# A change to a kernel

A Trainium2 kernel in raw Bass. Each change is traced through the code before it is run; then its result is given, and at the end why.

## The inputs

From the reference program:

~~~python
kernel_name = 'mk_gnn_preln_d2_gnn_r32_e39a25'
~~~

The reference program's inputs, by name, type and shape:

~~~text
x: float32 [3125, 128]
src: int32 [103125]
dst: int32 [103125]
edge_attr_64: float32 [103125, 64]
L0_gnn_W1: float32 [128, 256]
L0_gnn_a_src1: float32 [256]
L0_gnn_a_dst1: float32 [256]
L0_gnn_b1: float32 [256]
L0_gnn_W2: float32 [256, 128]
L0_gnn_a_src2: float32 [128]
L0_gnn_a_dst2: float32 [128]
L0_gnn_b2: float32 [128]
L1_gnn_W: float32 [128, 128]
L1_gnn_att_src: float32 [128]
L1_gnn_att_dst: float32 [128]
L1_gnn_bias: float32 [128]
L1_gnn_We: float32 [64, 128]
L1_gnn_be: float32 [128]
~~~

## The kernel

This version passes the check below. Parts that the changes do not touch are left out, as marked.

~~~python
from contextlib import ExitStack
import concourse.bass as bass
from concourse import mybir
def gat_stack_kernel(nc, x, edges, W1, a_src1, a_dst1, b1, W2, a_src2, a_dst2, b2,
                     W3, a_src3, a_dst3, b3, out):
    fp32, bf16 = mybir.dt.float32, mybir.dt.bfloat16
    i32, u8 = mybir.dt.int32, mybir.dt.uint8
    ALU, ACT, AX = mybir.AluOpType, mybir.ActivationFunctionType, mybir.AxisListType
    MAX_OVER_PARTITIONS = bass.bass_isa.ReduceOp.max
    N, D = x.shape
    E = edges.shape[0]
    H1 = W1.shape[1]
    KH = H1 // 128
    P = 125
    T = N // P
    WQ = 5
    NW = N // WQ
    WC = T * WQ
    WG = NW // P
    TW = P // WQ
    SLOTS = 256
    REAL = SLOTS - WQ
    KC = SLOTS // 128
    EP = E // P
    SAMPLE = 33
    NS = EP // SAMPLE
    CAP = 254
    CT = 5
    NC = T // CT
    CD = CT * P
    CW = CD // WQ
    RING = 5
    HW = D + 1
    AW = D + 2
    EX = EP + T
    U = 10
    EPS, SLOPE = 1e-5, 0.2
    SPAN_LIMIT = 110.0
    MAGIC = 12582912.0
# ... lines 40 to 43 left out
    rest_d = nc.dram_tensor("count_rest", (P, T, N), fp32).ap()
    ctx = ExitStack()
    with ctx:
        def sb(name, shape, dt=fp32):
            return ctx.enter_context(nc.sbuf_tensor(name, shape, dt))
        def sem(name):
            return ctx.enter_context(nc.semaphore(name))
        C = sb("C", [P, NW * WC], u8)
        C4 = C[:, :].rearrange("p (w t q) -> p w t q", t=T, q=WQ)
        xr = sb("xr", [P, T, D])
        hA = sb("hA", [P, T, HW])
        hB = sb("hB", [128, T * HW])
        hB3 = hB[0:P, :].rearrange("p (t f) -> p t f", f=HW)
        iota_t = hB[:, 0:P * TW * KC // 2].bitcast(bf16).rearrange("p (c n) -> p c n", c=P)
        scratch = sb("scratch", [128, 2 * P * TW * KC])
# ... lines 59 to 75 left out
        b2r = sb("b2r", [P, D])
        b3r = sb("b3r", [P, D])
# ... lines 78 to 95 left out
        ab = [sb(f"ab{L}", [P, T, 2]) for L in range(3)]
# ... lines 97 to 100 left out
        a_neg = sb("a_neg", [P, T])
        a_leak = sb("a_leak", [P, T])
        b_low = sb("b_low", [P, T])
        a_top = sb("a_top", [P, 1])
        is_fast = sb("is_fast", [P, 3])
        b_cut = sb("b_cut", [P, T])
        b_rest = sb("b_rest", [P, T])
        shift = sb("shift", [P, 1])
        floor = sb("floor", [P, T])
        row_fast = sb("row_fast", [P, T])
        back_fast = sb("back_fast", [P, T])
        mu = sb("mu", [P, CT])
        e_top = sb("e_top", [P, CT])
        m_top = sb("m_top", [P, CT])
        uv = sb("uv", [P, 2, CT])
        back = sb("back", [P, CT])
        kappa = sb("kappa", [P, T])
        zk = sb("zk", [P, 3, CT])
        rz = sb("rz", [P, CT])
# ... lines 120 to 122 left out
        before = sc_b[0:P, 0:NS * NW].rearrange("p (k w) -> p k w", k=NS)
        NSL = WG * SLOTS
        def slot_plane(i):
            return scratch[0:P, i * NSL:(i + 1) * NSL].rearrange("p (g e) -> p g e", g=WG)
        k_hi, k_lo, k_dl, k_ok, k_in = (slot_plane(i) for i in range(5))
        OH = P * TW * KC
# ... lines 129 to 131 left out
        g_at = 6 * EX
# ... lines 133 to 136 left out
        ringA = [scratch[0:P, i * CD:(i + 1) * CD] for i in range(RING)]
        ringB = [scratch[0:P, (RING + i) * CD:(RING + i + 1) * CD] for i in range(RING)]
        at = 2 * RING * CD
# ... lines 140 to 142 left out
        raw = scratch[0:P, at:at + CT * HW].rearrange("p (t f) -> p t f", f=HW)
        at += CT * HW
        agg = scratch[0:P, at:at + CT * D].rearrange("p (t f) -> p t f", f=D)
        at += CT * D
        gn = scratch[0:P, at:at + CT * D].rearrange("p (t f) -> p t f", f=D)
        at += CT * D
        featT = scratch[0:D, at:at + CD]
        at += CD
        h1T = scratch[:, at:at + KH * CD].rearrange("p (k n) -> p k n", k=KH)
        assert at + KH * CD <= 2 * OH and g_at + 1280 + U * 3 * P <= 2 * OH and NS * NW <= 4 * OH
        ps = ctx.enter_context(nc.psum_tensor("ps", [128, 8 * 512], fp32))
        def tiles(at, n=CT, width=P, rows=P):
            return ps[0:rows, at:at + 128 * n].rearrange("p (t c) -> p t c", c=128)[:, :, 0:width]
        def acc_at(t):
            return 512 * (t // 3) + HW * (t % 3)
        ROWU, ROWV, WORK = 1024, 1024 + 128 * CT, 2560
        def new_at(t):
            return WORK + 512 * (t // 3) + AW * (t % 3)
        acc3 = [ps[0:P, 0:3 * HW].rearrange("p (t f) -> p t f", f=HW),
# ... lines 162 to 166 left out
        HALF = [(0, (TW + 1) // 2, 0), ((TW + 1) // 2, TW, 2048)]
# ... lines 168 to 189 left out
        hots_ok = sem("hots_ok")
        half_ok = [sem("half0_ok"), sem("half1_ok")]
        half_out = [sem("half0_out"), sem("half1_out")]
        ones_col = sem("ones_col")
# ... lines 194 to 201 left out
        counts_done = sem("counts_done")
# ... lines 203 to 206 left out
        g0_ready = sem("g0_ready")
# ... lines 208 to 216 left out
        fast_ready = sem("fast_ready")
        back_ready = sem("back_ready")
        kappa_ready = sem("kappa_ready")
        raw_ready = sem("raw_ready")
        raw_used = sem("raw_used")
        z_lin = sem("z_lin")
        ext_ready = sem("ext_ready")
        extg_ready = sem("extg_ready")
        scal_lin = sem("scal_lin")
        scal_ready = sem("scal_ready")
        e_ready = sem("e_ready")
        mx_done = [sem(f"mx_done{L}") for L in range(3)]
        p_ready = sem("p_ready")
        pe_done = sem("pe_done")
        top_done = sem("top_done")
        top_T = sem("top_T")
        top_max = sem("top_max")
        m_lin = sem("m_lin")
        uv_ready = sem("uv_ready")
        rows_ready = sem("rows_ready")
        rz_ready = sem("rz_ready")
        feat_T = sem("feat_T")
# ... lines 239 to 243 left out
        res_lin = sem("res_lin")
        x2_ready = sem("x2_ready")
        g_ready = sem("g_ready")
        y_ready = sem("y_ready")
        out_done = sem("out_done")
        rest_in = sem("rest_in")
        rest_e = sem("rest_e")
        rest_mx = sem("rest_mx")
        rest_p = sem("rest_p")
        rest_pe = sem("rest_pe")
        N_WEIGHTS, N_CONSTS = 15, 6
        TOPS_IN = [17, 12, 16]
        TOP_PE = [18, 13, 17]
        M_AT = [(19, 20, 20, 21), (15, 16, 17, 18), (18, 19, 20, 21)]
        ROWS_PE = [22, 20, 22]
        Z_AT = (4, 5, 6)
        STATS = (11, 12)
        POST_PE = [(8, 11, 14), (16, None, 20), (None, None, None)]
        POST_ACT = [(13, 16, 19), (18, 21, 24), (None, None, None)]
        LAYERS = 3
        h_of = [hA[:, :, :], hB3, hA[:, :, :]]
        new_of = [hB3, hA[:, :, :], None]
        def step_no(L, c, s):
            return (L * NC + c) * T + s
        block = ctx.enter_context(nc.Block())
        @block.sync
        def _(sp):
            sp.dma_start(edge_sb[:, :, :], edges.rearrange("(p k) c -> p k c", p=P)).then_inc(edges_in, 16)
            sp.dma_start(xr[:, :, :], x_v).then_inc(x_in, 16)
            sp.dma_start(w1[:, :], W1).then_inc(weights_in, 16)
            sp.dma_start(w2[:, :, 0:D], W2.rearrange("(k p) f -> p k f", p=128)).then_inc(weights_in, 16)
            sp.dma_start(w3[:, 0:D], W3).then_inc(weights_in, 16)
            for k in range(KH):
                sp.dma_start(b1c[:, k:k + 1], b1[128 * k:128 * (k + 1)].unsqueeze(1)).then_inc(weights_in, 16)
            for i, a in enumerate((a_src1, a_dst1)):
                for k in range(KH):
                    sp.dma_start(av1[:, k, i:i + 1], a[128 * k:128 * (k + 1)].unsqueeze(1)).then_inc(weights_in, 16)
            for v, pair in ((av2, (a_src2, a_dst2)), (av3, (a_src3, a_dst3))):
                for i, a in enumerate(pair):
                    sp.dma_start(v[:, i:i + 1], a.unsqueeze(1)).then_inc(weights_in, 16)
            sp.dma_start(b2r[:, :], b2.unsqueeze(0).broadcast_to([P, D])).then_inc(weights_in, 16)
            sp.dma_start(b3r[:, :], b3.unsqueeze(0).broadcast_to([P, D])).then_inc(weights_in, 16)
            sp.wait_ge(flag_ok, 1)
            with sp.If(sp.value_load(general[0:1, 0:1], min_val=0, max_val=1)):
                with sp.Fori(0, P) as b:
                    first = sp.snap(b * WQ * WQ)
                    sp.wait_ge(gen_plane, b + 1)
                    sp.dma_start(rest_d[:, :, bass.ds(first, WQ * WQ)],
                                 g_plane.rearrange("p (t d) -> p t d", t=T)).then_inc(gen_stored, 16)
            def rest_loads(L, c):
                with sp.If(sp.value_load(general[0:1, 0:1], min_val=0, max_val=1)):
                    sp.wait_ge(gen_stored, 16 * P)
                    with sp.Fori(0, T) as s:
                        tile, first = sp.snap(s + 0), sp.snap(c * CD)
                        sp.wait_ge(rest_pe, step_no(L, c, s))
                        sp.wait_ge(counts_done, 1)
                        sp.dma_start(rest_sb, rest_d[:, bass.ds(tile, 1), bass.ds(first, CD)].rearrange(
                            "p t d -> p (t d)")).then_inc(rest_in, 16)
            def store(c):
                sp.wait_ge(y_ready, c + 1)
                sp.dma_start(out_v[:, bass.ds(c * CT, CT), :], xr[:, bass.ds(c * CT, CT), :]).then_inc(out_done, 16)
            for L in range(LAYERS - 1):
                with sp.Fori(0, NC) as c:
                    rest_loads(L, c)
            for c in range(NC):
                if c:
                    store(c - 1)
                rest_loads(LAYERS - 1, c)
            store(NC - 1)
            sp.wait_ge(out_done, 16 * NC)
        @block.gpsimd
        def _(pool):
# ... lines 316 to 322 left out
            g.memset(ident[:, :], 1.0).then_inc(consts, 1)
            pool.wait_ge(consts, 4)
            g.affine_select(out=ident[:, :], in_=ident[:, :], compare_op=ALU.is_equal, fill=0.0, base=0,
                            pattern=[[-1, 128]], channel_multiplier=1).then_inc(consts, 1)
            g.memset(neghalf[:, :], -0.5).then_inc(consts, 1)
            g.iota(iota_t, [[1, P], [0, TW * KC]], 0, channel_multiplier=0,
                   allow_small_or_imprecise_dtypes=True).then_inc(iota_ready, 1)
            pool.wait_ge(consts, N_CONSTS)
            pool.wait_ge(starts_ok, 1)
            for i in range(WG):
                g.indirect_dma_start(gathered[:, i, 0:2 * REAL], None, edges,
                                     bass.IndirectOffsetOnAxis(ap=start_i[:, i:i + 1], axis=0)
                                     ).then_inc(gather_in, 16)
            def norm_scalars(var, mean, r, nb, half, n):
                g.tensor_scalar(r, var, EPS, None, ALU.add).then_inc(ln_pool, 1)
                pool.wait_ge(ln_pool, n + 1)
                g.tensor_tensor(r, r, half, ALU.pow).then_inc(ln_pool, 1)
                g.tensor_scalar(nb, mean, -1.0, None, ALU.mult).then_inc(ln_pool, 1)
                pool.wait_ge(ln_pool, n + 3)
                g.tensor_tensor(nb, nb, r, ALU.mult).then_inc(ln_ready, 1)
            pool.wait_ge(ln_stats, 1)
            norm_scalars(mv[:, :, 1], mv[:, :, 0], rstd[:, :], nbias[:, :], neghalf[:, :], 0)
            pool.wait_ge(hots_ok, T)
            g.memset(hB3[:, :, D:HW], 1.0).then_inc(ones_col, 1)
            def extremes(L):
                pool.wait_ge(ext_ready, L + 1)
                g.partition_all_reduce(extg[:, :], ext[:, :], P, MAX_OVER_PARTITIONS).then_inc(extg_ready, 1)
            def scaled_sums(c):
                pool.wait_ge(rz_ready, c + 1)
                pool.wait_ge(feat_T, c)
                g.tensor_tensor(agg, raw[:, :, 0:D], rz[:, :].unsqueeze(2).broadcast_to([P, CT, D]),
                                ALU.mult).then_inc(raw_used, 1)
            def residual(L, c, bias, out_sem):
                n = L * NC + c
                xc = xr[:, c * CT:(c + 1) * CT, :]
                pool.wait_ge(rz_ready, n + 1)
                if n == NC:
                    pool.wait_ge(feat_T, NC)
                g.tensor_tensor(agg, raw[:, :, 0:D], rz[:, :].unsqueeze(2).broadcast_to([P, CT, D]),
                                ALU.mult).then_inc(raw_used, 1)
                pool.wait_ge(raw_used, n + 1)
                g.tensor_tensor(xc, xc, agg, ALU.add).then_inc(res_lin, 1)
                pool.wait_ge(res_lin, n - NC + 1)
                g.tensor_tensor(xc, xc, bias[:, :].unsqueeze(1).broadcast_to([P, CT, D]),
                                ALU.add).then_inc(out_sem, 1)
            def post(L, c):
                if L == 0:
                    scaled_sums(c)
                elif L == 1:
                    residual(L, c, b2r, x2_ready)
                    pool.wait_ge(ln_stats, c + 2)
                    pool.wait_ge(g_ready, c)
                    norm_scalars(mvc[:, :, 1], mvc[:, :, 0], rstd[:, 0:CT], nbias[:, 0:CT],
                                 neghalf[:, 0:CT], c * 3 + 3)
                else:
                    residual(L, c, b3r, y_ready)
            pool.wait_ge(weights_in, 16 * N_WEIGHTS)
            for L in range(LAYERS):
                extremes(L)
                for c in range(NC):
                    post(L, c)
        @block.vector
        def _(dve):
            v = nc.vector
            v.memset(ones_b[:, :], 1.0)
            v.memset(ones_f[:, :], 1.0)
            v.memset(zeros[:, :], 0.0).then_inc(dve_consts, 1)
            dve.wait_ge(edges_in, 16)
            v.tensor_copy(sampled[:, :], edge_sb[:, :, :].rearrange("p (k r) c -> p k r c", r=SAMPLE)[:, :, 0, 1]
                          ).then_inc(samples_ok, 1)
# ... lines 393 to 401 left out
            v.tensor_scalar(start_i[:, :], start_f[:, :], 0.0, float(E - REAL), ALU.max,
                            ALU.min).then_inc(starts_ok, 1)
            dve.wait_ge(x_in, 16)
            for t in range(T):
# ... lines 406 to 410 left out
            last.then_inc(ln_stats, 1)
            v.memset(hA[:, :, D:HW], 1.0).then_inc(dve_consts, 1)
            dve.wait_ge(gather_in, 16 * WG)
            src, dst = gath4[:, :, :, 0], gath4[:, :, :, 1]
            v.tensor_scalar(k_hi, src, 1.0 / P, -0.5 + 0.5 / P, ALU.mult, ALU.add).then_inc(keys_lin, 1)
            v.tensor_tensor(k_dl, dst, win_base[:, :].unsqueeze(2).broadcast_to([P, WG, SLOTS]),
                            ALU.subtract).then_inc(keys_lin, 1)
            dve.wait_ge(keys_lin, 1)
            v.tensor_scalar(k_hi, k_hi, MAGIC, MAGIC, ALU.add, ALU.subtract).then_inc(keys_lin, 1)
            dve.wait_ge(keys_lin, 2)
            v.tensor_scalar(k_in, k_dl, 0.0, None, ALU.is_ge).then_inc(keys_lin, 1)
            dve.wait_ge(keys_lin, 3)
            v.scalar_tensor_tensor(k_lo, k_hi, -float(P), src, ALU.mult, ALU.add).then_inc(keys_lin, 1)
# ... lines 424 to 435 left out
            def one_hots(t, i, behind):
                if behind:
                    dve.wait_ge(half_ok[1], t - 1)
                for hot, key in ((hot_lo[i], key_lo), (hot_col[i], key_col)):
                    keys = key[:, bass.ds(t * TW, TW), :].rearrange("p w k -> p (w k)")
                    last = v.tensor_tensor(hot, keys.unsqueeze(1).broadcast_to([128, P, TW * KC]), iota_t,
                                           ALU.is_equal)
                last.then_inc(hots_ok, 1)
# ... lines 444 to 452 left out
            with dve.If(dve.value_load(general[0:1, 0:1], min_val=0, max_val=1)):
                n = [0]
                def then(ins):
                    n[0] += 1
                    ins.then_inc(gen_lin, 1)
                    dve.wait_ge(gen_lin, n[0])
# ... lines 459 to 479 left out
                HAND = EX // U
                with dve.Fori(0, P) as b:
# ... lines 482 to 498 left out
                    last.then_inc(gen_plane, 1)
                    v.tensor_scalar(g_shift, g_shift, -float(WQ * WC), None, ALU.add).then_inc(gen_out, 1)
                    dve.wait_ge(gen_out, b + 1)
                dve.wait_ge(gen_stored, 16 * P)
            v.memset(rz[:, :], 0.0).then_inc(counts_done, 1)
            def scalars(L):
                a, b = ab[L][:, :, 0], ab[L][:, :, 1]
                dve.wait_ge(ab_ready, L + 1)
                v.tensor_scalar(a_neg[:, :], a, -1.0, None, ALU.mult).then_inc(ext_lin, 1)
                v.tensor_reduce(ext[:, 0:1], a, AX.X, ALU.max)
                dve.wait_ge(ext_lin, L + 1)
# ... lines 510 to 514 left out
                dve.wait_ge(scal_lin, 3 * L + 1)
                v.tensor_scalar(span[:, 1:2], span[:, 0:1], 1e-30, None, ALU.max).then_inc(scal_lin, 1)
                dve.wait_ge(scal_lin, 3 * L + 2)
                v.reciprocal(span[:, 2:3], span[:, 1:2]).then_inc(scal_lin, 1)
# ... lines 519 to 522 left out
            def layer_vectors(L, part):
# ... lines 524 to 529 left out
                elif part == 1:
                    dve.wait_ge(prep_lin, 2 * L + 1)
                    v.scalar_tensor_tensor(shift[:, :], span[:, 0:1], -(1.0 - SLOPE) / 2, a_top[:, :], ALU.mult,
                                           ALU.add).then_inc(shift_ready, 1)
                    v.tensor_scalar(is_fast[:, 1:2], is_fast[:, 0:1], -1.0, None, ALU.mult)
                    v.tensor_scalar(is_fast[:, 2:3], is_fast[:, 0:1], -1.0, 1.0, ALU.mult, ALU.add)
                    v.tensor_scalar(careful[:, :], is_fast[0:1, 0:1], 0.0, None, ALU.is_equal).then_inc(mode_ready, 1)
                    v.tensor_tensor(b_rest[:, :], b, b_cut[:, :], ALU.subtract).then_inc(prep_lin, 1)
                else:
                    dve.wait_ge(prep_lin, 2 * L + 2)
                    v.tensor_scalar(row_fast[:, :], b_cut[:, :], shift[:, :], is_fast[:, 0:1], ALU.add, ALU.mult)
                    v.tensor_scalar(back_fast[:, :], b_rest[:, :], shift[:, :], is_fast[:, 0:1], ALU.subtract,
                                    ALU.mult).then_inc(fast_ready, 1)
            def top_step(L, c, s):
                counts = C4[:, bass.ds(c * CW, CW), s, :]
                top = top_a.rearrange("p (w q) -> p w q", q=WQ)
                if s == 0:
                    if not (L == 0 and isinstance(c, int) and c == 0):
                        dve.wait_ge(top_T, L * NC + c)
                    v.tensor_scalar(top, counts, a_unit[:, 0:1], None, ALU.min).then_inc(top_done, 1)
                else:
                    dve.wait_ge(top_done, step_no(L, c, s))
                    v.scalar_tensor_tensor(top, counts, a_unit[:, s:s + 1], top, ALU.min,
                                           ALU.max).then_inc(top_done, 1)
            def top_rows(L, c, first, part):
                n = L * NC + c
                tc = bass.ds(c * CT, CT)
                if part == 0:
                    dve.wait_ge(top_T, n + 1)
                    v.tensor_reduce(mu[:, :], tiles(WORK), AX.X, ALU.max).then_inc(top_max, 1)
                elif part == 1:
                    dve.wait_ge(top_max, n + 1)
# ... lines 562 to 567 left out
                else:
# ... lines 569 to 571 left out
                    dve.wait_ge(m_lin, 3 * n + 2)
                    v.tensor_tensor(e_top[:, :], ab[L][:, tc, 1], m_top[:, :], ALU.subtract).then_inc(m_lin, 1)
                    v.scalar_tensor_tensor(uv[:, 1, :], ab[L][:, tc, 1], SLOPE, m_top[:, :], ALU.mult,
                                           ALU.subtract)
                    dve.wait_ge(fast_ready, L + 1)
                    v.scalar_tensor_tensor(back[:, :], m_top[:, :], is_fast[:, 1:2], back_fast[:, tc], ALU.mult,
                                           ALU.add).then_inc(back_ready, 1)
                    dve.wait_ge(m_lin, 3 * n + 3)
                    v.scalar_tensor_tensor(uv[:, 0, :], e_top[:, :], is_fast[:, 2:3], row_fast[:, tc], ALU.mult,
                                           ALU.add).then_inc(uv_ready, 1)
            def sums_inverse(L, c, part):
                n = L * NC + c
                z, r = zk[:, 1, :] if L == LAYERS - 1 else zk[:, 0, :], zk[:, 2, :]
                scale = kappa[:, bass.ds(c * CT, CT)]
                if part == 0:
                    dve.wait_ge(raw_ready, n + 1)
                    dve.wait_ge(kappa_ready, n + 1)
                    v.tensor_tensor(zk[:, 0, :], raw[:, :, D], scale, ALU.mult).then_inc(z_lin, 1)
                elif part == 1:
                    dve.wait_ge(z_lin, 3 * n + 1)
                    if L == LAYERS - 1:
                        v.tensor_scalar(z, zk[:, 0, :], 1e-16, None, ALU.add).then_inc(z_lin, 1)
                        dve.wait_ge(z_lin, 3 * n + 2)
                        v.reciprocal(r, z).then_inc(z_lin, 1)
                    else:
                        v.reciprocal(r, z).then_inc(z_lin, 2)
                else:
                    dve.wait_ge(z_lin, 3 * n + 3)
                    dve.wait_ge(raw_used, n)
                    v.tensor_tensor(rz[:, :], r, scale, ALU.mult).then_inc(rz_ready, 1)
            def statistics(c):
                dve.wait_ge(x2_ready, c + 1)
                dve.wait_ge(ln_ready, c + 1)
                for t in range(CT):
                    last = v.bn_stats(bn6c[:, t, :], xr[:, bass.ds(c * CT + t, 1), :].rearrange("p o f -> p (o f)"))
                last.then_inc(ln_lin, 1)
            def aggregate():
                for t in range(CT):
                    last = v.bn_aggr(mvc[:, t, :], bn6c[:, t, :])
                last.then_inc(ln_stats, 1)
            def rest_steps(L, c):
                with dve.If(dve.value_load(general[0:1, 0:1], min_val=0, max_val=1)):
                    with dve.Fori(0, T) as s:
                        dve.wait_ge(rest_e, step_no(L, c, s) + 1)
                        v.tensor_tensor(ringB[RING - 1], ringA[RING - 1], ringB[RING - 1], ALU.max).then_inc(rest_mx, 1)
                        dve.wait_ge(rest_mx, step_no(L, c, s) + 1)
                        dve.wait_ge(rest_in, 16 * (step_no(L, c, s) + 1))
                        v.scalar_tensor_tensor(ringA[RING - 1], ringB[RING - 1], 2.0, rest_sb, ALU.min,
                                               ALU.mult).then_inc(rest_p, 1)
            def chunk(L, c, first, last_chunk, two_exps):
                k = 0
                for s in range(T):
                    n = step_no(L, c, s)
                    A, B = ringA[s % RING], ringB[s % RING]
                    counts = C4[:, bass.ds(c * CW, CW), s, :]
                    if not first and s == STATS[1] and L == 1:
                        dve.wait_ge(ln_lin, c + 1)
                    dve.wait_ge(e_ready, n + 1)
                    if two_exps:
                        v.tensor_tensor(B, A, B, ALU.max).then_inc(mx_done[L], 1)
                        dve.wait_ge(mx_done[L], c * T + s + 1)
                        v.scalar_tensor_tensor(A.rearrange("p (w q) -> p w q", q=WQ),
                                               B.rearrange("p (w q) -> p w q", q=WQ), 2.0, counts,
                                               ALU.min, ALU.mult).then_inc(p_ready, 1)
                    else:
                        A3 = A.rearrange("p (w q) -> p w q", q=WQ)
                        v.scalar_tensor_tensor(A3, A3, floor[:, s:s + 1], counts, ALU.max,
                                               ALU.mult).then_inc(p_ready, 1)
                    if not last_chunk:
                        while k < T and k * TOPS_IN[L] // T == s:
                            top_step(L, c + 1, k)
                            k += 1
                        for part, at_ in enumerate(M_AT[L]):
                            if s == at_:
# ... lines 646 to 653 left out
                    if s == RING - 1 and two_exps:
                        rest_steps(L, c)
            def layer(L, two_exps):
                chunk(L, 0, True, False, two_exps)
                with dve.Fori(1, NC - 1) as c:
                    chunk(L, c, False, False, two_exps)
                chunk(L, NC - 1, False, True, two_exps)
# ... lines 661 to 681 left out
        def _(act):
# ... lines 683 to 685 left out
            a_.activation(w2T[:, :, :], ps[:, PREP + 256:PREP + 512].rearrange("p (k f) -> p k f", k=KH), ACT.Copy)
            a_.activation(w3T[:, :], ps[:, PREP + 512:PREP + 640], ACT.Copy).then_inc(prep_sb, 1)
            act.wait_ge(prep_v, 1)
            a_.activation(w1v[:, :], ps[:, VEC:VEC + 2], ACT.Copy)
# ... lines 690 to 718 left out
            a_.activation(ab[0][:, :, :], ps[0:P, AB0:AB0 + 2 * T].rearrange("p (t i) -> p t i", i=2),
                          ACT.Copy).then_inc(ab_ready, 1)
            def exps(A, B, a, al, out_sem):
                a_.activation(A.rearrange("p (t n) -> p t n", n=P), tiles(ROWU), ACT.Exp, bias=a)
                a_.activation(B.rearrange("p (t n) -> p t n", n=P), tiles(ROWV), ACT.Exp,
                              bias=al).then_inc(out_sem, 1)
            def rest_steps(L, c):
                act.wait_ge(flag_ok, 1)
                with act.If(act.value_load(general[0:1, 0:1], min_val=0, max_val=1)):
                    act.wait_ge(pe_done, step_no(L, c, RING))
                    with act.Fori(0, T) as s:
                        act.wait_ge(rest_pe, step_no(L, c, s))
                        one = bass.ds(s, 1)
                        exps(ringA[RING - 1], ringB[RING - 1], ab[L][:, one, 0], a_leak[:, one], rest_e)
            def move_sums(L, c):
                n = L * NC + c
                act.wait_ge(pe_done, step_no(L, c, T))
                act.wait_ge(raw_used, n)
                for i, (t0, t1) in enumerate(((0, 3), (3, CT))):
                    last = a_.activation(raw[:, t0:t1, :], acc3[i], ACT.Copy)
                last.then_inc(raw_ready, 1)
            def copy_featT(L, c):
                act.wait_ge(feat_T, L * NC + c + 1)
                a_.activation(featT.rearrange("p (t n) -> p t n", n=P), tiles(WORK, rows=D),
                              ACT.Copy).then_inc(feat_sb, 1)
            def hidden(c):
                act.wait_ge(h1_ps, c + 1)
                for k in range(KH):
                    last = a_.activation(h1T[:, k, :].rearrange("p (t n) -> p t n", n=P),
                                         tiles(WORK + 128 * CT * k, rows=128), ACT.Relu, bias=b1c[:, k:k + 1])
                last.then_inc(h1_sb, 1)
            def new_features(L, c):
                act.wait_ge(new_ps, L * NC + c + 1)
                if L == 0:
                    act.wait_ge(ones_col, 1)
                for i, (t0, t1) in enumerate(((0, 3), (3, CT))):
                    tc = bass.ds(c * CT + t0, t1 - t0)
                    a_.activation(new_of[L][:, tc, 0:D], new3[i][:, :, 0:D], ACT.Copy)
                    last = a_.activation(ab[L + 1][:, tc, :], new3[i][:, :, D:AW], ACT.Copy)
                last.then_inc(new_sb, 1)
            def normalise(c):
                act.wait_ge(ln_ready, c + 2)
                act.wait_ge(feat_T, NC + c)
                for t in range(CT):
                    one = bass.ds(c * CT + t, 1)
                    last = a_.activation(gn[:, t, :], xr[:, one, :].rearrange("p o f -> p (o f)"), ACT.Relu,
                                         bias=nbias[:, t:t + 1], scale=rstd[:, t:t + 1])
                last.then_inc(g_ready, 1)
            def chunk(L, c, first, two_exps):
                tc = bass.ds(c * CT, CT)
                for s in range(T):
                    if s == 0:
                        act.wait_ge(rows_ready, L * NC + c + 1)
                    if not (L == 0 and first and s < RING):
                        behind = RING - 2 if two_exps and s == 2 * RING - 1 else RING - 1
                        act.wait_ge(pe_done, step_no(L, c, s) - behind)
                    A = ringA[s % RING]
                    if two_exps:
                        exps(A, ringB[s % RING], ab[L][:, s, 0:1], a_leak[:, s:s + 1], e_ready)
                    else:
                        a_.activation(A.rearrange("p (t n) -> p t n", n=P), tiles(ROWU), ACT.Exp,
                                      bias=ab[L][:, s, 0:1]).then_inc(e_ready, 1)
                    if s == 0:
                        act.wait_ge(back_ready, L * NC + c + 1)
                        a_.activation(kappa[:, tc], back[:, :], ACT.Exp).then_inc(kappa_ready, 1)
                    if not first:
                        if s == RING - 2:
                            move_sums(L, c - 1)
# ... lines 787 to 798 left out
                    if s == RING - 1 and two_exps:
                        rest_steps(L, c)
            def layer(L, two_exps):
                chunk(L, 0, True, two_exps)
                with act.Fori(1, NC) as c:
                    chunk(L, c, False, two_exps)
            for L in range(LAYERS):
                act.wait_ge(shift_ready, L + 1)
                a_.activation(floor[:, :], ab[L][:, :, 0], ACT.Exp, bias=shift[:, :],
                              scale=SLOPE).then_inc(floor_ready, 1)
                act.wait_ge(counts_done, 1)
                act.wait_ge(mode_ready, L + 1)
                with act.If(act.value_load(careful[0:1, 0:1], min_val=0, max_val=1)):
                    layer(L, True)
                with act.Else():
                    layer(L, False)
                move_sums(L, NC - 1)
                if L == 0:
                    copy_featT(L, NC - 1)
                    hidden(NC - 1)
                if L == 1:
# ... lines 820 to 826 left out
        def _(pe):
# ... lines 828 to 857 left out
            def count(t, i):
                pe.wait_ge(hots_ok, t + 1)
                for j, (w0, w1_, at_) in enumerate(HALF):
                    pe.wait_ge(half_out[j], t)
                    for w in range(w0, w1_):
                        o = at_ + 128 * (w - w0)
                        for k in range(KC):
                            last = mm(ps[0:P, o:o + WC], hot_lo[i][:, :, KC * w + k], hot_col[i][:, :, KC * w + k],
                                      start=(k == 0), stop=(k == KC - 1))
                    last.then_inc(half_ok[j], 1)
            def attention_terms(c):
                for t in range(CT):
                    n = AB0 + 2 * (c * CT + t)
                    last = mm(ps[0:P, n:n + 2], featT0[:, P * t:P * (t + 1)], w1v[:, :], start=True, stop=True)
                last.then_inc(ab0_ps, 1)
            pe.wait_ge(keys_sb, 1)
            pe.wait_ge(g0_ready, 1)
            for c in range(NC):
                with pe.Fori(c * CT, (c + 1) * CT - 1, 2) as t:
# ... lines 877 to 886 left out
            with pe.If(pe.value_load(general[0:1, 0:1], min_val=0, max_val=1)):
                HAND = EX // U
# ... lines 889 to 904 left out
            def top_transpose(L, c, first):
                n = L * NC + c
                pe.wait_ge(top_done, step_no(L, c, T))
                if not (L == 0 and first):
                    pe.wait_ge(top_max, n)
                for t in range(CT):
                    last = tr(ps[0:P, WORK + 128 * t:WORK + 128 * t + P], top_a[:, P * t:P * (t + 1)],
                              ident[0:P, 0:P])
                last.then_inc(top_T, 1)
            def rows(L, c, first, two_exps):
                n = L * NC + c
                pe.wait_ge(uv_ready, n + 1)
                if not (L == 0 and first):
                    pe.wait_ge(e_ready, step_no(L, c, 0))
                for i, at_ in enumerate((ROWU, ROWV) if two_exps else (ROWU,)):
                    for t in range(CT):
                        last = tr(ps[0:P, at_ + 128 * t:at_ + 128 * t + P],
                                  uv[:, i, t:t + 1].broadcast_to([P, P]), ident[0:P, 0:P])
                last.then_inc(rows_ready, 1)
            def products(L, A, feat, out_sem, last_of_group):
                for t in range(CT):
                    last = mm(ps[0:P, acc_at(t):acc_at(t) + HW], A[:, P * t:P * (t + 1)], feat,
                              start=False, stop=last_of_group, skip_group_check=last_of_group and t not in (2, CT - 1))
                last.then_inc(out_sem, 1)
            def rest_steps(L, c):
                with pe.If(pe.value_load(general[0:1, 0:1], min_val=0, max_val=1)):
                    with pe.Fori(0, T) as s:
                        pe.wait_ge(rest_p, step_no(L, c, s) + 1)
                        products(L, ringA[RING - 1], h_of[L][:, bass.ds(s, 1), :].rearrange("p o f -> p (o f)"),
                                 rest_pe, False)
            def feat_transposes(L, c, source, ready, n, tops=None):
                pe.wait_ge(ready, n)
                pe.wait_ge(top_max, L * NC + (c if tops is None else tops) + 1)
                for t in range(CT):
                    last = tr(ps[0:D, WORK + 128 * t:WORK + 128 * t + P], source[:, t, :], ident[0:P, 0:P])
                last.then_inc(feat_T, 1)
            def hidden(c):
                pe.wait_ge(feat_sb, c + 1)
                for k in range(KH):
                    for t in range(CT):
                        o = WORK + 128 * (CT * k + t)
                        last = mm(ps[:, o:o + P], w1[:, 128 * k:128 * (k + 1)], featT[:, P * t:P * (t + 1)],
                                  start=True, stop=True)
                last.then_inc(h1_ps, 1)
# ... lines 949 to 959 left out
                    else:
                        last = mm(o, featT[:, P * t:P * (t + 1)], w3[:, :], start=True, stop=True)
                last.then_inc(new_ps, 1)
            def chunk(L, c, first, last_chunk, two_exps):
                if not (L == 0 and first):
                    pe.wait_ge(raw_ready, L * NC + c)
                for at_, n in ((0, 3 * HW), (512, 2 * HW)):
                    mm(ps[0:P, at_:at_ + n], zeros[:, 0:P], zeros[:, 0:n], start=True, stop=False)
                for s in range(T):
                    pe.wait_ge(p_ready, step_no(L, c, s) + 1)
                    products(L, ringA[s % RING], h_of[L][:, s, :], pe_done, s == T - 1)
                    if s == RING - 1 and two_exps:
                        rest_steps(L, c)
                    if s == TOP_PE[L] and not last_chunk:
                        if L == 0 and not first:
                            pe.wait_ge(new_sb, c)
                        if L == 1 and not first:
                            pe.wait_ge(new_sb, NC + c - 1)
                        top_transpose(L, c + 1, False)
# ... lines 979 to 987 left out
                    if s == ROWS_PE[L] and not last_chunk:
                        rows(L, c + 1, False, two_exps)
            def layer(L, two_exps):
                rows(L, 0, True, two_exps)
                chunk(L, 0, True, False, two_exps)
                with pe.Fori(1, NC - 1) as c:
                    chunk(L, c, False, False, two_exps)
                chunk(L, NC - 1, False, True, two_exps)
# ... lines 996 to 1011 left out
def kernel(**inputs):
# ... lines 1013 to 1028 left out
    aps = {n: nc.dram_tensor("in_" + n, a.shape, mb.dt.from_np(a.dtype), kind="ExternalInput").ap()
           for n, a in arrays.items()}
    out = nc.dram_tensor("out", inputs["x"].shape, mb.dt.float32, kind="ExternalOutput").ap()
# ... lines 1032 to 1035 left out
~~~

## The check

Each version is built for the chip and then run in the instruction-level simulator with its race detector on. The run must end, and the outputs must be finite and agree with the reference within bounds. A version can fail by a data race, a semaphore race, a deadlock, NaN or inf, wrong values, a read of memory that it has not written, or a refusal by the build. The simulator fills memory that was never written with NaN and refuses most reads of bytes that still belong to an earlier tile.

## Change 1, to the kernel above

~~~diff
--- before.py
+++ after.py
@@ -107,6 +107,8 @@
         b_rest = sb("b_rest", [P, T])
         shift = sb("shift", [P, 1])
         floor = sb("floor", [P, T])
+        to_relu = sb("to_relu", [P, T])
+        to_exp = sb("to_exp", [P, T])
         row_fast = sb("row_fast", [P, T])
         back_fast = sb("back_fast", [P, T])
         mu = sb("mu", [P, CT])
@@ -149,7 +151,9 @@
         featT = scratch[0:D, at:at + CD]
         at += CD
         h1T = scratch[:, at:at + KH * CD].rearrange("p (k n) -> p k n", k=KH)
-        assert at + KH * CD <= 2 * OH and g_at + 1280 + U * 3 * P <= 2 * OH and NS * NW <= 4 * OH
+        at += KH * CD
+        c_bf = scratch[0:P, at:at + CD // 2 + 1].bitcast(bf16)[:, 0:CD]
+        assert at + CD <= 2 * OH and g_at + 1280 + U * 3 * P <= 2 * OH and NS * NW <= 4 * OH
         ps = ctx.enter_context(nc.psum_tensor("ps", [128, 8 * 512], fp32))
         def tiles(at, n=CT, width=P, rows=P):
             return ps[0:rows, at:at + 128 * n].rearrange("p (t c) -> p t c", c=128)[:, :, 0:width]
@@ -225,6 +229,12 @@
         scal_lin = sem("scal_lin")
         scal_ready = sem("scal_ready")
         e_ready = sem("e_ready")
+        e_pool = [sem(f"e_pool{L}") for L in range(3)]
+        relu_done = [sem(f"relu_done{L}") for L in range(3)]
+        counts_bf = sem("counts_bf")
+        x_ready = sem("x_ready")
+        q_ready = sem("q_ready")
+        b2_added = sem("b2_added")
         mx_done = [sem(f"mx_done{L}") for L in range(3)]
         p_ready = sem("p_ready")
         pe_done = sem("pe_done")
@@ -252,19 +262,27 @@
         rest_p = sem("rest_p")
         rest_pe = sem("rest_pe")
         N_WEIGHTS, N_CONSTS = 15, 6
-        TOPS_IN = [17, 12, 16]
-        TOP_PE = [18, 13, 17]
-        M_AT = [(19, 20, 20, 21), (15, 16, 17, 18), (18, 19, 20, 21)]
-        ROWS_PE = [22, 20, 22]
+        TOPS_IN = [19, 13, 18]
+        TOP_PE = [19, 14, 18]
+        M_AT = [(20, 20, 21, 21), (15, 16, 17, 18), (19, 20, 20, 21)]
+        ROWS_PE = [22, 19, 22]
         Z_AT = (4, 5, 6)
-        STATS = (11, 12)
-        POST_PE = [(8, 11, 14), (16, None, 20), (None, None, None)]
-        POST_ACT = [(13, 16, 19), (18, 21, 24), (None, None, None)]
+        POST_POOL = (8, 10, 12, 17)
+        STATS = (13, 14)
+        POST_PE = [(10, 12, 15), (19, None, 22), (None, None, None)]
+        POST_ACT = [(14, 17, 20), (21, 23, 24), (None, None, None)]
         LAYERS = 3
         h_of = [hA[:, :, :], hB3, hA[:, :, :]]
         new_of = [hB3, hA[:, :, :], None]
         def step_no(L, c, s):
             return (L * NC + c) * T + s
+        POOL_S = tuple(range(2, T - 1, 3))
+        def pool_before(s):
+            return sum(1 for i in POOL_S if i < s)
+        def pool_no(L, c, s):
+            return (L * NC + c) * len(POOL_S) + pool_before(s)
+        def dve_no(L, c, s):
+            return (L * NC + c) * (T - len(POOL_S)) + s - pool_before(s)
         block = ctx.enter_context(nc.Block())
         @block.sync
         def _(sp):
@@ -342,45 +360,76 @@
                 g.tensor_tensor(nb, nb, r, ALU.mult).then_inc(ln_ready, 1)
             pool.wait_ge(ln_stats, 1)
             norm_scalars(mv[:, :, 1], mv[:, :, 0], rstd[:, :], nbias[:, :], neghalf[:, :], 0)
-            pool.wait_ge(hots_ok, T)
-            g.memset(hB3[:, :, D:HW], 1.0).then_inc(ones_col, 1)
             def extremes(L):
                 pool.wait_ge(ext_ready, L + 1)
                 g.partition_all_reduce(extg[:, :], ext[:, :], P, MAX_OVER_PARTITIONS).then_inc(extg_ready, 1)
+            def blocks(L, c, s0, s1):
+                for s in POOL_S:
+                    if s0 <= s < s1:
+                        A = ringA[s % RING]
+                        pool.wait_ge(counts_bf, pool_no(L, c, s) + 1)
+                        pool.wait_ge(x_ready, pool_no(L, c, s) + 1)
+                        g.tensor_tensor(A, A, c_bf, ALU.mult).then_inc(q_ready, 1)
+                        i = POOL_S.index(s) + 1
+                        if i < len(POOL_S):
+                            widen(c, POOL_S[i])
+                        elif L * NC + c + 1 < LAYERS * NC:
+                            widen((c + 1) % NC, POOL_S[0])
+            def widen(c, s):
+                g.tensor_copy(c_bf.rearrange("p (w q) -> p w q", q=WQ),
+                              C4[:, c * CW:(c + 1) * CW, s, :]).then_inc(counts_bf, 1)
             def scaled_sums(c):
                 pool.wait_ge(rz_ready, c + 1)
                 pool.wait_ge(feat_T, c)
                 g.tensor_tensor(agg, raw[:, :, 0:D], rz[:, :].unsqueeze(2).broadcast_to([P, CT, D]),
                                 ALU.mult).then_inc(raw_used, 1)
-            def residual(L, c, bias, out_sem):
+            def residual(L, c, part):
                 n = L * NC + c
                 xc = xr[:, c * CT:(c + 1) * CT, :]
-                pool.wait_ge(rz_ready, n + 1)
-                if n == NC:
-                    pool.wait_ge(feat_T, NC)
-                g.tensor_tensor(agg, raw[:, :, 0:D], rz[:, :].unsqueeze(2).broadcast_to([P, CT, D]),
-                                ALU.mult).then_inc(raw_used, 1)
-                pool.wait_ge(raw_used, n + 1)
-                g.tensor_tensor(xc, xc, agg, ALU.add).then_inc(res_lin, 1)
-                pool.wait_ge(res_lin, n - NC + 1)
-                g.tensor_tensor(xc, xc, bias[:, :].unsqueeze(1).broadcast_to([P, CT, D]),
-                                ALU.add).then_inc(out_sem, 1)
-            def post(L, c):
-                if L == 0:
+                if part == 0:
+                    pool.wait_ge(rz_ready, n + 1)
+                    if n == NC:
+                        pool.wait_ge(feat_T, NC)
+                    g.tensor_tensor(agg, raw[:, :, 0:D], rz[:, :].unsqueeze(2).broadcast_to([P, CT, D]),
+                                    ALU.mult).then_inc(raw_used, 1)
+                elif part == 1:
+                    pool.wait_ge(raw_used, n + 1)
+                    g.tensor_tensor(xc, xc, agg, ALU.add).then_inc(x2_ready if L == 1 else res_lin, 1)
+                elif L == 2:
+                    pool.wait_ge(res_lin, c + 1)
+                    g.tensor_tensor(xc, xc, b3r[:, :].unsqueeze(1).broadcast_to([P, CT, D]),
+                                    ALU.add).then_inc(y_ready, 1)
+            def post(L, c, part):
+                if L == 0 and part == 0:
                     scaled_sums(c)
-                elif L == 1:
-                    residual(L, c, b2r, x2_ready)
+                elif L and part < 3:
+                    residual(L, c, part)
+                elif L == 1 and part == 3:
                     pool.wait_ge(ln_stats, c + 2)
                     pool.wait_ge(g_ready, c)
                     norm_scalars(mvc[:, :, 1], mvc[:, :, 0], rstd[:, 0:CT], nbias[:, 0:CT],
                                  neghalf[:, 0:CT], c * 3 + 3)
-                else:
-                    residual(L, c, b3r, y_ready)
             pool.wait_ge(weights_in, 16 * N_WEIGHTS)
+            pool.wait_ge(g0_ready, 1)
+            g.tensor_tensor(xr[:, :, :], xr[:, :, :], b2r[:, :].unsqueeze(1).broadcast_to([P, T, D]),
+                            ALU.add).then_inc(b2_added, 1)
+            pool.wait_ge(hots_ok, T)
+            g.memset(hB3[:, :, D:HW], 1.0).then_inc(ones_col, 1)
+            pool.wait_ge(b2_added, 1)
+            pool.wait_ge(counts_done, 1)
+            widen(0, POOL_S[0])
             for L in range(LAYERS):
                 extremes(L)
                 for c in range(NC):
-                    post(L, c)
+                    s = 0
+                    for part, at_ in enumerate(POST_POOL):
+                        blocks(L, c, s, at_)
+                        if c:
+                            post(L, c - 1, part)
+                        s = at_
+                    blocks(L, c, s, T)
+                for part in range(4):
+                    post(L, NC - 1, part)
         @block.vector
         def _(dve):
             v = nc.vector
@@ -537,6 +586,9 @@
                     v.tensor_tensor(b_rest[:, :], b, b_cut[:, :], ALU.subtract).then_inc(prep_lin, 1)
                 else:
                     dve.wait_ge(prep_lin, 2 * L + 2)
+                    a = ab[L][:, :, 0]
+                    v.tensor_scalar(to_relu[:, :], a, 1.0 - SLOPE, shift[:, :], ALU.mult, ALU.subtract)
+                    v.tensor_scalar(to_exp[:, :], a, SLOPE, shift[:, :], ALU.mult, ALU.add)
                     v.tensor_scalar(row_fast[:, :], b_cut[:, :], shift[:, :], is_fast[:, 0:1], ALU.add, ALU.mult)
                     v.tensor_scalar(back_fast[:, :], b_rest[:, :], shift[:, :], is_fast[:, 0:1], ALU.subtract,
                                     ALU.mult).then_inc(fast_ready, 1)
@@ -626,14 +678,20 @@
                     counts = C4[:, bass.ds(c * CW, CW), s, :]
                     if not first and s == STATS[1] and L == 1:
                         dve.wait_ge(ln_lin, c + 1)
-                    dve.wait_ge(e_ready, n + 1)
+                    mine = s not in POOL_S
                     if two_exps:
+                        dve.wait_ge(e_ready if mine else e_pool[L],
+                                    dve_no(L, c, s) + 1 if mine else pool_no(0, c, s) + 1)
                         v.tensor_tensor(B, A, B, ALU.max).then_inc(mx_done[L], 1)
                         dve.wait_ge(mx_done[L], c * T + s + 1)
-                        v.scalar_tensor_tensor(A.rearrange("p (w q) -> p w q", q=WQ),
-                                               B.rearrange("p (w q) -> p w q", q=WQ), 2.0, counts,
-                                               ALU.min, ALU.mult).then_inc(p_ready, 1)
-                    else:
+                        if mine:
+                            v.scalar_tensor_tensor(A.rearrange("p (w q) -> p w q", q=WQ),
+                                                   B.rearrange("p (w q) -> p w q", q=WQ), 2.0, counts,
+                                                   ALU.min, ALU.mult).then_inc(p_ready, 1)
+                        else:
+                            v.tensor_scalar(A, B, 2.0, None, ALU.min).then_inc(x_ready, 1)
+                    elif mine:
+                        dve.wait_ge(e_ready, dve_no(L, c, s) + 1)
                         A3 = A.rearrange("p (w q) -> p w q", q=WQ)
                         v.scalar_tensor_tensor(A3, A3, floor[:, s:s + 1], counts, ALU.max,
                                                ALU.mult).then_inc(p_ready, 1)
@@ -769,12 +827,19 @@
                 for s in range(T):
                     if s == 0:
                         act.wait_ge(rows_ready, L * NC + c + 1)
+                    if not two_exps and s + 1 in POOL_S:
+                        a_.activation(ringB[(s + 1) % RING].rearrange("p (t n) -> p t n", n=P), tiles(ROWU), ACT.Relu,
+                                      bias=to_relu[:, s + 1:s + 2]).then_inc(relu_done[L], 1)
                     if not (L == 0 and first and s < RING):
                         behind = RING - 2 if two_exps and s == 2 * RING - 1 else RING - 1
                         act.wait_ge(pe_done, step_no(L, c, s) - behind)
                     A = ringA[s % RING]
                     if two_exps:
-                        exps(A, ringB[s % RING], ab[L][:, s, 0:1], a_leak[:, s:s + 1], e_ready)
+                        exps(A, ringB[s % RING], ab[L][:, s, 0:1], a_leak[:, s:s + 1],
+                             e_pool[L] if s in POOL_S else e_ready)
+                    elif s in POOL_S:
+                        act.wait_ge(relu_done[L], pool_no(0, c, s) + 1)
+                        a_.activation(A, ringB[s % RING], ACT.Exp, bias=to_exp[:, s:s + 1]).then_inc(x_ready, 1)
                     else:
                         a_.activation(A.rearrange("p (t n) -> p t n", n=P), tiles(ROWU), ACT.Exp,
                                       bias=ab[L][:, s, 0:1]).then_inc(e_ready, 1)
@@ -807,6 +872,7 @@
                 a_.activation(floor[:, :], ab[L][:, :, 0], ACT.Exp, bias=shift[:, :],
                               scale=SLOPE).then_inc(floor_ready, 1)
                 act.wait_ge(counts_done, 1)
+                act.wait_ge(fast_ready, L + 1)
                 act.wait_ge(mode_ready, L + 1)
                 with act.If(act.value_load(careful[0:1, 0:1], min_val=0, max_val=1)):
                     layer(L, True)
@@ -915,7 +981,7 @@
                 n = L * NC + c
                 pe.wait_ge(uv_ready, n + 1)
                 if not (L == 0 and first):
-                    pe.wait_ge(e_ready, step_no(L, c, 0))
+                    pe.wait_ge(e_ready, dve_no(L, c, 0))
                 for i, at_ in enumerate((ROWU, ROWV) if two_exps else (ROWU,)):
                     for t in range(CT):
                         last = tr(ps[0:P, at_ + 128 * t:at_ + 128 * t + P],
@@ -966,7 +1032,10 @@
                 for at_, n in ((0, 3 * HW), (512, 2 * HW)):
                     mm(ps[0:P, at_:at_ + n], zeros[:, 0:P], zeros[:, 0:n], start=True, stop=False)
                 for s in range(T):
-                    pe.wait_ge(p_ready, step_no(L, c, s) + 1)
+                    if s in POOL_S:
+                        pe.wait_ge(q_ready, pool_no(L, c, s) + 1)
+                    else:
+                        pe.wait_ge(p_ready, dve_no(L, c, s) + 1)
                     products(L, ringA[s % RING], h_of[L][:, s, :], pe_done, s == T - 1)
                     if s == RING - 1 and two_exps:
                         rest_steps(L, c)
~~~

### Trace

1. Hunks in order.
   - New SBUF `to_relu`, `to_exp` [P, T].
   - New view `c_bf` in `scratch` after `h1T`, and a changed assert.
   - New semaphores `e_pool[3]`, `relu_done[3]`, `counts_bf`, `x_ready`, `q_ready`, `b2_added`.
   - Schedule tables moved; `POST_POOL` and the counters `POOL_S`, `pool_no`, `dve_no` added.
   - GpSimd: `blocks`, `widen`, split `residual`, `b2r` added into `xr` early, `ones_col` moved.
   - DVE: `to_relu`, `to_exp` written; ring steps split by `mine`.
   - ACT: early Relu into `ringB`, Exp from `ringB`, wait on `fast_ready`.
   - PE: `rows` and `chunk` wait with new counts.

2. Sizes. `M_AT` and `POST_ACT` reach 24, and `w3T` with 128 columns gives D = 128. With T = 25: N = 3125, NC = 5, CD = 625, CW = 125, OH = 125·25·2 = 6250, `scratch` = 12500 words. Rings take 6250, then `raw` 645, `agg` and `gn` 640 each, `featT` 625, `h1T` 1250: 10050 plus the unseen lines 140 to 142. Adding the asserted 625 gives 10675, which leaves 1825 for those lines; two CD-wide buffers (`top_a`, `rest_sb`) would use 1250. `c_bf` takes 313 words, 626 bf16, cut to 625 = 125·5. It fits on this account. SBUF growth is 200 bytes and ten semaphores are added.

3. Counters. `POOL_S` = 2, 5, 8, 11, 14, 17, 20, 23: eight Pool steps, seventeen DVE steps. `dve_no(0,0,0)+1` = 1; s=3 gives 3−1+1 = 3, the third DVE step; s=24 gives 24−8+1 = 17. Chunk 1, s=0 gives 18. `pool_no(0,1,2)+1` = 9. `e_ready`, `p_ready` and `q_ready` advance once per matching step in both branches, so the values agree. `e_pool[L]` and `relu_done[L]` use `pool_no(0, c, s)` and are per layer, which fits the fact that each counts in only one branch.

4. Can `x_ready` have two unordered producers? ACT increments it in the fast branch, DVE in the careful one, and `careful` selects one branch per layer. Layers are separated by `ab_ready` and `shift_ready`. Pool sees one producer per layer.

5. `c_bf`. The initial `widen(0, 2)` brings `counts_bf` to 1, and block s=2 waits for 1. After its multiply `widen(c, 5)` brings it to 2. After s=23, `widen((c+1)%NC, 2)` serves the next chunk, and is skipped only after the last. The multiply reads `c_bf` before `widen` overwrites it; each Q7 core handles its own 16 partitions in turn, so the overwrite stays behind the read on its own core. The read after the write has `counts_bf`. Counts are u8, at most 255, exact in bf16. All operands are SBUF, which GpSimd may access. Earlier uses of those bytes end before `counts_done`, which Pool waits on; ACT's ring writes into `scratch` stand behind the same semaphore.

6. Arithmetic in the fast branch. Old: max(exp(u+a), exp(0.2a+shift))·count. New: relu(u+0.8a−shift), then exp(that+0.2a+shift) = exp(max(u+a, 0.2a+shift)). These are equal. In the careful branch DVE writes min(B, 2) into A and Pool multiplies by the counts: the same product.

7. Relu is issued before the `pe_done` wait. Could it overwrite a live `ringB`? In the fast branch only ACT touches `ringB`: the slot for s=17 (2) was read by the Exp at s=2, much earlier on the strict FIFO queue. Exp reads after `relu_done`. A preceding careful layer's DVE reads of `ringB` end before `ab_ready` of the next layer. No foreign reader remains.

8. ROWU overwrite. `rows(L, c+1)` waits for `e_ready` at `dve_no(L, c+1, 0)`, 17 more per chunk. The last increment is the s=24 Exp, behind the last Relu (s=22) on ACT. In the careful branch the s=23 pair uses `e_pool`, but s=24 follows it on ACT. Banks 2 to 4 are thus free.

9. New constants. `to_relu` and `to_exp` read `shift`, written before the `b_rest` increment of `prep_lin`, and DVE waits `2*L+2`. ACT waits `fast_ready, L+1`, incremented by a later DVE instruction. A new cycle? ACT's first chunk already needs `rows_ready`, hence `uv_ready`, which DVE issues after its own `fast_ready` wait. None arises. Rewriting for L+1 follows `ab_ready`, after ACT's last use.

10. Early bias. `xr` += `b2r` runs after `weights_in` (all 15) and `g0_ready`. The producer of `g0_ready` is left out; PE takes one wait on it for all chunks, so a single count stands for the whole first normalisation. Layer 0 reads no `xr` afterwards in the printed lines. Layer 1 part 1 adds `agg` and signals `x2_ready`; x+b2+agg is unchanged in value. `b2_added` is waited before later Pool work. `res_lin` is now incremented only in layer 2, and the wait is `c + 1`: 1 to 5. Correct.

11. Pool order and deadlock, middle chunk of layer 1. Blocks 2, 5; part 0 needs `rz_ready`, produced at DVE step 6 from `raw` moved at ACT step 3. Block 8; part 1 gives `x2_ready`. Blocks 11, 14; part 3 needs `ln_stats` from DVE steps 13 and 14, and statistics need `x2_ready`, already given. Then blocks 17, 20, 23. `g_ready` ≥ c−1 concerns the previous chunk. `ln_pool` starts after 3 and uses c·3+3.

12. Tight PE/ACT point: layer 1, `ROWS_PE` = 19. PE has posted 20 `pe_done` of this chunk and waits for the s=24 Exp, which needs 24−4 = 20: just met. Do ACT's earlier posts block it? The table suggests normalise at 21, feature copy at 23, new features at 24; their dispatch lines are left out. PE's post dispatch sits before `rows`, so the transposes at 19 need `g_ready` (ACT 21, needing 17 done) and feed the copy at 23. The new-feature wait would follow the s=24 Exp, as the printed chunk puts posts after the exps. `uv_ready` comes from DVE step 18.

13. Layer 0: transposes at 10, copy at ACT 14 (needs 10 done, PE has 11); hidden at PE 12, ACT 17 (needs 13, PE 15's wait follows 16 done); new features at ACT 20. `TOP_PE` 19 waits for `new_sb` from ACT 20, which needs 16 done. Top steps end at 24·19//25 = 18; DVE step 20 waits for `top_T` after that. Layer 1: 24·13//25 = 12, `TOP_PE` 14, `M_AT` 15. Layer 2: 17, 18, 19. All advance.

14. Moved startup waits. Pool waits `counts_done` before `extremes(0)`; DVE signals it before `scalars`, which feeds `ext_ready`. `ones_col` still comes behind `hots_ok`, and ACT needs it only in `new_features`. The `rest_steps` slot 4 is not a Pool slot at s=4; s=9 waits for 6 `pe_done`, past the rest products.

15. Weighing: no printed line gives a fault. The riskiest new access is the Relu into `ringB` ahead of `pe_done`, closed because only ACT uses that slot in the fast branch, with `relu_done` before the Exp. Remaining doubt lies in the unseen post dispatch and the producer of `g0_ready`. The forecast is a pass.

Verdict before the run: it passes the check (chance of passing: 82 in 100).

### Result

The version failed with a data race.

~~~text
RaceCondition: Single-core race (core 0)
WRITE(scratch) without proper synchronization with prior op READ(scratch) which is Pool instruction #28, but this WRITE is only synchronized with Pool instructions through #26.
Prior Instruction I-403 :  PL TensorTensor wait:S[x_ready]>=1 out=[dt.float32@scratch_set+1250:[[12500, 125], [1, 625]]] in=[dt.float32@scratch_set+1250:[[12500, 125], [1, 625]], dt.bfloat16@scratch_set+22600:[[25000, 125], [1, 625]]] op=AluOpType.mult  update:S[q_ready]++1
Current Instruction I-404 :  PL TensorCopy out=[dt.bfloat16@scratch_set+22600:[[25000, 125], [1, 625]]] in=[dt.uint8@C_set+25:[[78125, 125], [125, 125], [1, 5]]]  update:S[counts_bf]++1
~~~

## Trying a fix

The message names two adjacent Pool instructions. I-403 is the multiply in `blocks` for s=2, reading `c_bf` at bf16 offset 22600; I-404 is the `g.tensor_copy` of `widen(c, 5)`, writing the same 625 elements. I-403 increments `q_ready`, but Pool never waits on it, so I-404 is ordered only through Pool #26, while the read is #28. `counts_bf` orders only the read after the write. The line `widen(c, POOL_S[i])` set this off, and the `elif` call repeats it between chunks. Step 5 took per-core order as enough; the check needs a completion wait. A repair can wait for the multiply's `q_ready` count before either call. One wait directly behind the multiply serves both; `widen` itself has no layer number, and its first call has no earlier multiply.

~~~diff
--- before.py
+++ after.py
@@ -371,4 +371,5 @@
                         pool.wait_ge(x_ready, pool_no(L, c, s) + 1)
                         g.tensor_tensor(A, A, c_bf, ALU.mult).then_inc(q_ready, 1)
+                        pool.wait_ge(q_ready, pool_no(L, c, s) + 1)
                         i = POOL_S.index(s) + 1
                         if i < len(POOL_S):
~~~

The n-th Pool multiply raises `q_ready` to n, exactly the count `pool_no(L, c, s) + 1`, so each overwrite of `c_bf` follows its last read. The wait depends only on an instruction already issued and adds no cycle. Reuse of `agg` in layer 1 is ordered through `x2_ready` and `ln_stats`, in layer 2 through `res_lin`. Likely remaining risk: the left-out producer of `g0_ready` and the left-out post dispatch. A pass is more likely. Chance of passing: 86 in 100.

The patched version passed the check.

The run confirms that waiting for the multiply's own `q_ready` count removes the reported race and exposes no second fault; the patched version was not run on a chip. It cures what the check found and keeps the whole change. The wait is wider than needed in one spot: after the s=23 multiply of layer 2's last chunk no `widen` follows.

## Why change 1 failed

The rule comes from the message: for this check, a Pool write that follows a Pool read of the same bytes needs a wait or an explicit drain that covers the read's completion, and queue order does not count. The wait may be on the read's own semaphore or on one raised after the read has completed. Before the change Pool had no `c_bf` to refill, and its reused buffer `agg` was protected by waits: `feat_T` in layer 0 and `res_lin` in layers 1 and 2.

On a chip the pair looks harmless (not run). Both instructions cover 125 partitions from start partition 0, so each Q7 core rewrites only partitions it reads itself. The Trainium skill's GPSIMD Engine Reference says a core starts the next instruction once it finishes its share of the last; the hazard it states is between different cores. Only the checker objects, and it is stricter than that page.

The trace in hindsight. Step 5 met the exact pair and closed it wrongly: "each Q7 core handles its own 16 partitions in turn, so the overwrite stays behind the read on its own core". That argues for the chip, but the forecast concerned a run with the race detector on. The claim of step 15 that no printed line gives a fault fell with it.

The printed code pointed the other way: `norm_scalars` waits on `ln_pool` between dependent Pool instructions, and printed DVE chains such as those on `keys_lin` and `z_lin` wait on their own semaphores between dependent steps. Those waits order reads after writes; the waits that protect `agg` are the closer precedent for an overwrite.

Step 7 leaned on "the strict FIFO queue" for the Relu. The better closure is `pe_done`: at s=15 ACT waits for 11 of the first chunk's steps, so step 2's Exp, multiply and products have completed before the Relu for s=17. Step 8 is different and stands: PE waits for the `e_ready` increment of the s=24 Exp, and a later increment on a compute instruction of an engine covers the compute instructions before it on that engine, as in `exps`, where only the second activation increments.

Step 2 says `M_AT` reaches 24; its largest entry is 21. Its space estimate was right: 11300 + 625 = 11925, within 12500.

To carry over. When a change adds a single-buffered Pool operand that is refilled right after its reader, look for a wait before the refill that covers the reader's completion, directly on the reader's semaphore or through one raised behind it. The mapping of Q7 cores to partitions can settle the chip's behaviour but does not satisfy this race detector.
